# A change to a kernel

A Trainium2 kernel in raw Bass. Each change is traced through the code before it is run; then its result is given, and at the end why.

## The inputs

From the reference program:

~~~python
kernel_name = 'mk_decoder_preln_d1_seqx_r8_5eba38'
~~~

The reference program's inputs, by name, type and shape:

~~~text
x: float32 [2, 256, 512]
ctx_4096: float32 [2, 512, 512]
L0_attn_norm_w: float32 [512]
L0_attn_in_proj_w: float32 [18560, 512]
L0_attn_conv_w: float32 [10240, 4]
L0_attn_conv_b: float32 [10240]
L0_attn_dt_bias: float32 [128]
L0_attn_A_log: float32 [128]
L0_attn_Dp: float32 [128]
L0_attn_gnorm_w: float32 [8192]
L0_attn_out_proj_w: float32 [512, 8192]
L0_xattn_x1_scale: float32 [1]
L0_xattn_x1_zp: float32 [1]
L0_xattn_x2_scale: float32 [1]
L0_xattn_x2_zp: float32 [1]
L0_ffn_W: float32 [512, 512]
L0_ffn_b: float32 [512]
L0_ffn_A: float32 [512, 32]
L0_ffn_Bmat: float32 [32, 512]
L0_ffn_LiMEs: float32 [8, 32]
~~~

## The kernel

This version passes the check below. Parts that the changes do not touch are left out, as marked.

~~~python
import concourse.bass as bass
from concourse import mybir
from contextlib import ExitStack
D = 512
B, S = 2, 256
T = B * S
P = 128
TT = T // P
KT = D // P
HEADS, HD, GROUPS = 128, 64, 8
INNER = HEADS * HD
PAIRS = INNER // P
PPG = PAIRS // GROUPS
TAPS = 4
W_IN = 2 * KT * P
W_ALL = W_IN + D
N_PAR = 8
W_ROW = W_ALL + N_PAR
BC_W = 2 * KT * P
BC_ROW = BC_W + 2 * (TAPS + 1)
CTX = 512
EXPERTS, RANK = 8, 32
GATE = RANK + EXPERTS
MJ = S + P
EPS, EPS_RMS, EPS_G = 1e-5, 1e-5, 1e-5
CENTRE = 128.0
ROUND = 1.5 * 2.0 ** 23
OUT_SCALE = 16.0 / RANK
WARM_UP = 40
EARLY = 92
NEVER = -3.0e38
def late(count):
    return not isinstance(count, int) or count > 0
def build(nc, x_d, ctx_d, wdt_d, dtpar_d, normw_d, wmain_d, wbc_d, quant_d, wffn_d, ffnb_d,
          gate_d, bmat_d, limes_d, limest_d, out_d):
    f32, f32r, bf16 = mybir.dt.float32, mybir.dt.float32r, mybir.dt.bfloat16
    ALU, ACT, AX = mybir.AluOpType, mybir.ActivationFunctionType, mybir.AxisListType
    ds = bass.ds
    with ExitStack() as ctx:
        def sb(name, shape, dt=f32):
            return ctx.enter_context(nc.sbuf_tensor(name, shape, dt))
        def sem(name):
            return ctx.enter_context(nc.semaphore(name))
        cs_dram = nc.dram_tensor("cs_rows", [HEADS, T], f32).ap()
# ... lines 45 to 52 left out
        wout_hi = sb("wout_hi", [P, 4, D], f32r)
# ... lines 54 to 123 left out
        def ctxq(n):
            return ctx_raw[:, n - 1, :].bitcast(bf16)[:, 0:D] if n else ctx_first[:]
        def wffn(k, lower):
            if k < 2:
                return (wbc_lo if lower else wbc_hi)[:, k * D:(k + 1) * D]
            return (wffn_lo if lower else wffn_hi)[:, (k - 2) * D:(k - 1) * D]
        ps_out = ctx.enter_context(nc.psum_tensor("ps_out", [P, TT, D], f32))
        ps_h = ctx.enter_context(nc.psum_tensor("ps_h", [P, T], f32))
        ps_z = ctx.enter_context(nc.psum_tensor("ps_z", [P, T], f32))
        ps_y = ctx.enter_context(nc.psum_tensor("ps_y", [P, T], f32))
        ps_t = ctx.enter_context(nc.psum_tensor("ps_t", [P, T], f32))
# ... lines 135 to 143 left out
        pe_hid, pe_gate, pe_bc, pe_cb = sem("pe_hid"), sem("pe_gate"), sem("pe_bc"), sem("pe_cb")
        pe_tr, pe_y, pe_out, pe_ss = sem("pe_tr"), sem("pe_y"), sem("pe_out"), sem("pe_ss")
        act_tap, act_hid, act_gate = sem("act_tap"), sem("act_hid"), sem("act_gate")
        act_tapbc, act_bc, act_exp = sem("act_tapbc"), sem("act_bc"), sem("act_exp")
        act_yhi, act_sq = sem("act_yhi"), sem("act_sq")
        dve_conv, dve_convbc, dve_hiddt = sem("dve_conv"), sem("dve_convbc"), sem("dve_hiddt")
        low_win, low_wout, low_wbc, dve_cb = sem("low_win"), sem("low_wout"), sem("low_wbc"), sem("dve_cb")
        dve_m, dve_v, dve_yg, dve_ylo = sem("dve_m"), sem("dve_v"), sem("dve_yg"), sem("dve_ylo")
        dve_ms, dve_acc = sem("dve_ms"), sem("dve_acc")
        hi_win, pool_wout, hi_wbc = sem("hi_win"), sem("pool_wout"), sem("hi_wbc")
        pool_own, pool_sel = sem("pool_own"), sem("pool_sel")
        pool_sq, pool_rstd = sem("pool_sq"), sem("pool_rstd")
        act_ctx, dve_ctx, dve_half = sem("act_ctx"), sem("dve_ctx"), sem("dve_half")
# ... lines 157 to 166 left out
        def slots(eng, slot):
            for k in range(PPG):
                slot(eng, k, 0, k, True, False)
            with eng.Fori(1, GROUPS - 1) as g:
                for k in range(PPG):
                    slot(eng, PPG * g + k, g, k, False, False)
            for k in range(PPG):
                slot(eng, PPG * (GROUPS - 1) + k, GROUPS - 1, k, False, True)
        block = ctx.enter_context(nc.Block())
        @block.sync
        def _(eng):
# ... lines 178 to 183 left out
            for r in range(4):
                eng.dma_start(w_raw[:, r, :], wmain_d[r]).then_inc(w_in[r], 16)
            eng.dma_start(qpar[:], quant_d.rearrange("a n -> (a n)").partition_broadcast(P)).then_inc(qpar_in, 16)
            eng.dma_start(ctx_raw[:], ctx_d.rearrange("b (k p) d -> p (b k) d", p=P)).then_inc(ctx_in, 16)
            eng.wait_ge(pre_dve, DVE_CS)
            eng.dma_start(cs_dram, csT).then_inc(cs_out, 16)
            eng.wait_ge(cs_out, 16)
            def slot(eng, s, g, k, first, last):
                r = k % 4
                if not (first and k < 4):
                    if late(s - 3):
                        eng.wait_ge(dve_ylo, s - 3)
                    eng.dma_start(w_raw[:, r, :], wmain_d[s]).then_inc(w_in[r], 16)
                if first and k == 1:
                    eng.wait_ge(pre_pe, PE_TOK)
                if late(s - 1):
                    eng.wait_ge(act_exp, s - 1)
                for b in range(B):
                    eng.dma_start(csx[:, k % 2, b, :, 0:S],
                                  cs_dram[ds(2 * s, 2), b * S:(b + 1) * S].unsqueeze(0).broadcast_to([P, 2, S])
                                  ).then_inc(csx_in[k % 2], 16)
                if first and k == 4:
                    eng.dma_start(biasb[:], ffnb_d.rearrange("a n -> (a n)").partition_broadcast(P)).then_inc(ffn_in, 16)
                    eng.dma_start(gate_raw[:], gate_d).then_inc(ffn_in, 16)
                    eng.dma_start(limes[:], limes_d).then_inc(ffn_in, 16)
                    eng.dma_start(limesT[:], limest_d).then_inc(ffn_in, 16)
                if k == 1:
                    eng.wait_ge(act_bc, 2 * g + 2)
                    if last:
                        eng.dma_start(bc_raw[:, 0:BC_W], wffn_d[:, 0:2 * D]).then_inc(bc_in, 16)
                    else:
                        eng.dma_start(bc_raw[:], wbc_d[g + 1]).then_inc(bc_in, 16)
                if last and k == 6:
                    eng.wait_ge(low_wbc, GROUPS + 1)
                    eng.dma_start(bc_raw[:, 0:BC_W], wffn_d[:, 2 * D:]).then_inc(bc_in, 16)
            slots(eng, slot)
            eng.wait_ge(pe_ss, GROUPS)
            eng.dma_start(bmat, bmat_d).then_inc(bmat_in, 16)
            for t in range(TT):
# ... lines 223 to 226 left out
        def _(eng):
# ... lines 228 to 233 left out
            eng.tensor_tensor(rstd[:], ms[:], half_neg[:], ALU.pow).then_inc(pre_pool, 1)
            def split_in(r4, r2):
                eng.tensor_scalar(win_hi[:, r2, :], w_raw[:, r4, 0:W_IN], 1.0, 0.0, ALU.mult,
                                  ALU.add).then_inc(hi_win, 1)
            def split_out(r4):
                eng.tensor_scalar(wout_hi[:, r4, :], w_raw[:, r4, W_IN:W_ALL], 1.0, 0.0,
                                  ALU.mult, ALU.add).then_inc(pool_wout, 1)
            def lower_in(r4, r2, n):
                eng.wait_ge(hi_win, n)
                eng.tensor_tensor(win_lo[:, r2, :], w_raw[:, r4, 0:W_IN], win_hi[:, r2, :].bitcast(f32),
                                  ALU.subtract).then_inc(low_win, 1)
            def lower_out(r4, n):
                eng.wait_ge(pool_wout, n)
                eng.tensor_tensor(wout_lo[:, r4, :], w_raw[:, r4, W_IN:W_ALL], wout_hi[:, r4, :].bitcast(f32),
                                  ALU.subtract).then_inc(low_wout, 1)
            def lower_bc(n):
                eng.wait_ge(hi_wbc, n)
                eng.tensor_tensor(wbc_lo[:], bc_raw[:, 0:BC_W], wbc_hi[:].bitcast(f32),
                                  ALU.subtract).then_inc(low_wbc, 1)
            eng.wait_ge(w_in[0], 16)
            lower_bc(1)
            lower_in(0, 0, 1)
            split_out(0)
            lower_out(0, 1)
            for t in range(TT):
                eng.wait_ge(pre_dve, DVE_RES)
                eng.wait_ge(pre_pe, KT)
                eng.tensor_scalar(acc[:, t, :], acc[:, t, :], resid[:, 0, t:t + 1], resid[:, 1, t:t + 1], ALU.mult,
                                  ALU.add).then_inc(pre_pool, 1)
            eng.wait_ge(w_in[1], 16)
            split_in(1, 1)
            split_out(1)
            lower_in(1, 1, 2)
            lower_out(1, 2)
            def own_sums(s, r2):
                eng.tensor_copy(cs_own[:, r2], cs_tok[:, :, ds(2 * s, 2)]).then_inc(pool_own, 1)
            never = eng.to_reg(NEVER)
            def select(r2):
                blocks = csx[:, r2].rearrange("p b h m -> p (b h) m")
                for to, at in ((0, 0), (S, P)):
                    eng.affine_select(out=blocks[:, :, to:to + P], in_=blocks[:, :, at:at + P],
                                      compare_op=ALU.is_ge, fill=never, base=0, pattern=[[0, 2 * B], [1, P]],
                                      channel_multiplier=-1).then_inc(pool_sel, 1)
            eng.wait_ge(pre_act, ACT_TOK)
            own_sums(0, 0)
            eng.wait_ge(csx_in[0], 32)
            select(0)
            def slot(eng, s, g, k, first, last):
                r2, r4 = k % 2, k % 4
                n4 = (k + 1) % 4
                if first and k == 0:
                    own_sums(1, 1)
                    eng.wait_ge(csx_in[1], 32)
                    select(1)
                    return
                if k == 2 and not first:
                    eng.wait_ge(dve_ms, g)
                    eng.tensor_tensor(rstd[:], ms[:], half_neg[:], ALU.pow).then_inc(pool_rstd, 1)
                if not (last and k == PPG - 1):
                    eng.wait_ge(w_in[n4], 16 * (2 * g + (k + 1) // 4 + 1))
                    if late(s):
                        eng.wait_ge(pe_gate, s)
                    if late(s - 2):
                        eng.wait_ge(pe_out, s - 2)
                if k == 4:
                    eng.wait_ge(bc_in, 16 * (g + 2))
                    eng.wait_ge(pe_bc, 2 * g + 2)
                if not (last and k == PPG - 1):
                    if late(s):
                        eng.wait_ge(act_exp, s)
                    own_sums(s + 1, 1 - r2)
                if not (last and k == PPG - 1):
                    split_in(n4, (k + 1) % 2)
                    split_out(n4)
                    eng.wait_ge(csx_in[1 - r2], 32 * (4 * g + (k + 1) // 2 + 1))
                    lower_in(n4, (k + 1) % 2, s + 2)
                    select(1 - r2)
                    lower_out(n4, s + 2)
                if k == 4:
                    eng.tensor_scalar(wbc_hi[:], bc_raw[:, 0:BC_W], 1.0, 0.0, ALU.mult, ALU.add).then_inc(hi_wbc, 1)
                    lower_bc(g + 2)
                sum_squares(s, g, k, first)
            def sum_squares(s, g, k, first):
                n = (k - 2) % PPG
                gs = g if k >= 2 else g - 1
                if n == 0 or (first and k < 2):
                    return
                eng.wait_ge(act_sq, s - 1)
                if n == 1:
                    if late(gs):
                        eng.wait_ge(pe_ss, gs)
                    eng.tensor_tensor(sqacc[:], sq[:, 0, :], sq[:, 1, :], ALU.add).then_inc(pool_sq, 1)
                else:
                    eng.wait_ge(pool_sq, (PPG - 1) * gs + n - 1)
                    eng.tensor_tensor(sqacc[:], sqacc[:], sq[:, n % 2, :], ALU.add).then_inc(pool_sq, 1)
            slots(eng, slot)
            sum_squares(PAIRS, GROUPS, 0, False)
            eng.wait_ge(dve_ms, GROUPS)
            eng.tensor_tensor(rstd[:, 0:1], ms[:, 0:1], half_neg[:, 0:1], ALU.pow).then_inc(pool_rstd, 1)
            eng.tensor_tensor(rstd[:, 1:TT], ms[:, 1:TT], half_neg[:, 1:TT], ALU.pow).then_inc(pool_rstd, 1)
            def root(r, t):
                eng.wait_ge(ln_var, TT * r + t + 1)
                eng.tensor_tensor(lnr[:, r, t:t + 1], lnv[:, r, t:t + 1], half_neg[:, 0:1],
                                  ALU.pow).then_inc(ln_root, 1)
            def add_bias(t):
                eng.wait_ge(ffn_in, 64)
                eng.wait_ge(ln_out, t + 1)
                eng.tensor_tensor(acc[:, t, :], acc[:, t, :], biasb[:], ALU.add).then_inc(bias_add, 1)
            for r in range(2):
                for t in range(TT):
# ... lines 344 to 347 left out
        def _(eng):
# ... lines 349 to 370 left out
            def tap_bc(which, g, bank, out):
                base = BC_W + which * (TAPS + 1)
                eng.wait_ge(pe_bc, 2 * g + which + 1)
                if late(2 * g):
                    eng.wait_ge(act_bc, 2 * g + which)
                eng.activation(out, bank[:], ACT.Identity, bias=bc_raw[:, base + TAPS:base + TAPS + 1],
                               scale=bc_raw[:, base + TAPS - 1:base + TAPS]).then_inc(act_tapbc, 1)
            def silu_bc(which, g, src):
                eng.wait_ge(dve_convbc, 6 * g + 3 * which + 3)
                if late(2 * g):
                    eng.wait_ge(pe_cb, 2 * g)
                eng.activation(bcT[:, which, :], src, ACT.Silu).then_inc(act_bc, 1)
            def tap(s, g, k):
                r4 = k % 4
                eng.wait_ge(pe_hid, s + 1)
                eng.wait_ge(w_in[r4], 16 * (2 * g + k // 4 + 1))
                if late(s):
                    eng.wait_ge(act_hid, s)
                eng.activation(conv[:], ps_h[:], ACT.Identity, bias=w_raw[:, r4, W_ALL + 4:W_ALL + 5],
                               scale=w_raw[:, r4, W_ALL + 3:W_ALL + 4]).then_inc(act_tap, 1)
            eng.wait_ge(pre_dve, DVE_ONEP)
            eng.activation(logs, onep, ACT.Ln).then_inc(pre_act, 1)
# ... lines 393 to 396 left out
            def slot(eng, s, g, k, first, last):
                if k == 0 and first:
# ... lines 399 to 403 left out
                    silu_bc(1, g, gate[:, 1, :])
                    hidden(s, k)
                    gates(s, k)
                    decays(s, k)
                    return
                if first and k == 1:
                    tap(s, g, k)
                    decays(s, k)
                    scale_context(0)
                    hidden(s, k)
                    gates(s, k)
                    return
                decays(s, k, 0)
                finish_y(s, g, k, first)
                decays(s, k, 1)
                if k == PPG - 1 and not last:
                    tap_bc(0, g + 1, ps_z, conv_bc[:])
                if k == 0:
                    tap_bc(1, g, ps_z, conv_bc[:])
                tap(s, g, k)
                if first:
                    scale_context(k - 1)
                if last and k == 4:
                    scale_context(PPG - 1)
                if k == PPG - 1 and not last:
                    silu_bc(0, g + 1, conv_bc[:])
                if k == 0:
                    silu_bc(1, g, conv_bc[:])
                hidden(s, k)
                gates(s, k)
            def decays(s, k, part=None):
                r2 = k % 2
                if part != 1:
                    eng.wait_ge(pool_own, s + 1)
                    eng.wait_ge(pool_sel, 2 * s + 2)
                    if late(s - 1):
                        eng.wait_ge(pe_y, s - 1)
                for b in range(B) if part is None else (part,):
                    for h in range(2):
                        for t, lo, n in ((2 * b, 0, S), (2 * b + 1, S, P)):
                            done = eng.activation(decay[:, r2, b, h, lo:lo + n], csx[:, r2, b, h, lo:lo + n],
                                                  ACT.Exp, bias=cs_own[:, r2, t, h:h + 1])
                if part != 0:
                    done.then_inc(act_exp, 1)
            def hidden(s, k):
                eng.wait_ge(dve_conv, 3 * s + 3)
                if late(s - 1):
                    eng.wait_ge(dve_v, s - 1)
                eng.activation(hidT[:, k % 2, :], conv[:], ACT.Silu).then_inc(act_hid, 1)
            def gates(s, k):
                eng.wait_ge(pe_gate, s + 1)
                if late(s - 1):
                    eng.wait_ge(dve_yg, s - 1)
                eng.activation(gate[:, k % 2, :], ps_z[:], ACT.Silu).then_inc(act_gate, 1)
            def scale_context(k):
                if k == 0:
                    eng.wait_ge(ctx_in, 16)
                    eng.wait_ge(dve_half, 11)
                eng.activation(ctx_raw[:, k, :], ctx_raw[:, k, :], ACT.Identity, bias=qpar[:, 3:4],
                               scale=qinv[:, 1:2]).then_inc(act_ctx, 1)
            def finish_y(s, g, k, first):
                q2, q4 = k % 2, (k - 2) % 4
                eng.wait_ge(dve_yg, s - 1)
                if late(s - 3):
                    eng.wait_ge(pe_out, s - 3)
                eng.activation(y_hi[:, q2, :], yg[:, q2, :], ACT.Copy,
                               scale=w_raw[:, q4, W_ALL + 6:W_ALL + 7]).then_inc(act_yhi, 1)
                if not (first and k < 4):
                    gs, ks = (g, k - 4) if k >= 4 else (g - 1, k - 4 + PPG)
                    eng.wait_ge(pool_sq, (PPG - 1) * gs + max(ks, 1))
                eng.activation(sq[:, q2, :], yg[:, q2, :], ACT.Square).then_inc(act_sq, 1)
            slots(eng, slot)
            eng.wait_ge(bc_in, 16 * (GROUPS + 2))
            eng.activation(wffn_hi[:], bc_raw[:, 0:BC_W], ACT.Copy).then_inc(ffn_split, 1)
            eng.wait_ge(ffn_in, 64)
            eng.activation(gate_hi[:], gate_raw[:], ACT.Copy).then_inc(gate_split, 1)
            finish_y(PAIRS, GROUPS, 0, False)
            finish_y(PAIRS + 1, GROUPS, 1, False)
            def column_sums(b):
                eng.wait_ge(c_mm, b + 1)
                eng.wait_ge(act_exp, PAIRS)
                eng.activation(ctxsum[0:1, b, :], work[2 + b][0:1, :], ACT.Identity, bias=qcon[0:1, 3:4],
                               scale=qcon[0:1, 0:1]).then_inc(c_sum, 1)
            def scaled(t):
                eng.wait_ge(q_shift, t + 1)
                eng.wait_ge(act_exp, PAIRS)
                eng.activation(qscaled[:, t, :], acc[:, t, :], ACT.Relu, bias=shiftq[:, t:t + 1],
                               scale=lnr[:, 0, t:t + 1]).then_inc(q_scaled, 1)
            def centred(t):
                eng.wait_ge(q_whole, t + 1)
                eng.wait_ge(dve_yg, PAIRS)
                eng.activation(qround[:, t, :], qscaled[:, t, :], ACT.Identity, bias=unround[:]).then_inc(q_round, 1)
            def q_turned(t):
                eng.wait_ge(q_tr, t + 1)
                eng.wait_ge(dve_v, PAIRS)
                eng.activation(qT[:, t, :], ps_out[:, t, :].bitcast(bf16)[:, 0:D], ACT.Copy).then_inc(q_copy, 1)
            def row_sums(t):
                eng.wait_ge(x_mm, t + 1)
                eng.activation(rowsum[:, t:t + 1], ps_out[:, t, D // 2:D // 2 + 1], ACT.Copy,
                               scale=qcon[:, 5:6]).then_inc(r_sum, 1)
            def n_upper(t):
                eng.wait_ge(n_tr, t + 1)
                eng.activation(xT_hi[:, t, :], ps_out[:, t, :], ACT.Copy).then_inc(n_hi, 1)
            def gate_copy(t):
                eng.wait_ge(g_mm, t + 1)
                eng.activation(zh[:, t * P:(t + 1) * P], ps_out[0:GATE, t, 0:P], ACT.Copy).then_inc(g_copy, 1)
# ... lines 510 to 535 left out
            eng.wait_ge(bmat_in, 16)
            eng.wait_ge(dve_ylo, PAIRS)
            eng.wait_ge(out_tile, TT)
            eng.activation(bst[0:RANK, :], bmat, ACT.Copy).then_inc(bst_done, 1)
# ... lines 540 to 550 left out
        def _(eng):
            n_pre = [0]
            def pre(ins):
                n_pre[0] += 1
                ins.then_inc(pre_dve, 1)
# ... lines 556 to 578 left out
            eng.wait_ge(pre_pool, POOL_RSTD)
            pre(eng.tensor_scalar(resid[:, 0, :], rstd[:], 1.0, None, ALU.add))
            pre(eng.scalar_tensor_tensor(out=resid[:, 1, :], in0=mv[:, :, 0], scalar=-1.0, in1=rstd[:],
                                         op0=ALU.mult, op1=ALU.mult))
# ... lines 583 to 590 left out
            eng.wait_ge(pre_act, ACT_SIZE + 1)
            pre(eng.tensor_scalar(onep, expo, 1.0, None, ALU.add))
            assert n_pre[0] == DVE_ONEP
            eng.wait_ge(pre_dve, n_pre[0])
            pre(eng.scalar_tensor_tensor(out=rest, in0=onep, scalar=-1.0, in1=expo, op0=ALU.add, op1=ALU.subtract))
            def convolve(out, src, w, done, count):
                src_b = src.rearrange("p (b t) -> p b t", b=B)
                out_b = out.rearrange("p (b t) -> p b t", b=B)
                for n, back in enumerate((1, 2, 3)):
                    if n:
                        eng.wait_ge(done, count + n)
                    eng.scalar_tensor_tensor(out=out_b[:, :, back:], in0=src_b[:, :, 0:S - back],
                                             scalar=w[:, TAPS - 1 - back:TAPS - back], in1=out_b[:, :, back:],
                                             op0=ALU.mult, op1=ALU.add).then_inc(done, 1)
            def conv_group(which, g, bank, out):
                base = BC_W + which * (TAPS + 1)
                eng.wait_ge(act_tapbc, 2 * g + which + 1)
                convolve(out, bank[:], bc_raw[:, base:base + TAPS], dve_convbc, 6 * g + 3 * which)
# ... lines 609 to 615 left out
            pre(eng.tensor_scalar(expo, dtT, negA[:], -1.0, ALU.mult, ALU.mult))
            eng.wait_ge(pre_dve, n_pre[0])
            for b in range(B):
                pre(eng.tensor_tensor_scan(csT[:, b * S:(b + 1) * S], onesT[:, b * S:(b + 1) * S],
                                           expo[:, b * S:(b + 1) * S], 0.0, ALU.mult, ALU.add))
            assert n_pre[0] == DVE_CS
            conv_group(0, 0, ps_z, conv_bc[:])
            def slot(eng, s, g, k, first, last):
                if not (first and k < 2):
                    combine(s, k)
                if not (first and k == 0):
                    scale_hidden(s, k)
                if k == 2 and not first:
                    add_group(g - 1)
                if not (first and k == 0):
                    mask(s, g, k)
                if not (first and k < 2):
                    lower_y(s, k)
                if k == PPG - 1 and not last:
                    conv_group(0, g + 1, ps_z, conv_bc[:])
                if k == 0 and not first:
                    conv_group(1, g, ps_z, conv_bc[:])
                conv_hidden(s, k)
                if k == 0 and first:
                    conv_group(1, g, ps_y, gate[:, 1, :])
                if k == 0:
                    if late(s):
                        eng.wait_ge(dve_m, s)
                    eng.wait_ge(pe_cb, 2 * g + 1)
                    eng.tensor_copy(cbm[:, 1, :], ps_h[:, 0:MJ]).then_inc(dve_cb, 1)
                    eng.wait_ge(pe_cb, 2 * g + 2)
                    eng.tensor_copy(cbm[:, 0, :], ps_t[:, 0:MJ]).then_inc(dve_cb, 1)
                if k == 1 and not first:
                    mean_squares(g - 1)
                if first and k == 0:
                    constants()
                if first and k >= 2:
                    quantise_context(k - 2)
                if first and k == PPG - 1:
                    eng.wait_ge(pre_pool, POOL_RSTD + TT)
                if last and k in (4, 5):
                    quantise_context(k + 2)
            def mask(s, g, k):
                eng.wait_ge(act_exp, s)
                if k == 1:
                    eng.wait_ge(dve_cb, 2 * g + 2)
                q2 = (k - 1) % 2
                eng.tensor_tensor(decay[:, q2], decay[:, q2], cbm[:].unsqueeze(2).broadcast_to([P, B, 2, MJ]),
                                  ALU.mult).then_inc(dve_m, 1)
            def conv_hidden(s, k):
                eng.wait_ge(act_tap, s + 1)
                convolve(conv[:], ps_h[:], w_raw[:, k % 4, W_ALL:W_ALL + TAPS], dve_conv, 3 * s)
            def constants():
                eng.tensor_copy(identb[:], ident[:]).then_inc(dve_half, 1)
                eng.wait_ge(qpar_in, 16)
                for n in range(2):
                    eng.reciprocal(qinv[:, n:n + 1], qpar[:, 2 * n:2 * n + 1]).then_inc(dve_half, 1)
                    eng.tensor_scalar(qcon[:, n:n + 1], qpar[:, 2 * n + 1:2 * n + 2], -1.0, CENTRE, ALU.mult,
                                      ALU.add).then_inc(dve_half, 1)
                eng.tensor_tensor(qcon[:, 2:3], qpar[:, 0:1], qpar[:, 2:3], ALU.mult).then_inc(dve_half, 1)
                eng.tensor_tensor(qcon[:, 4:5], qpar[:, 0:1], qpar[:, 0:1], ALU.mult).then_inc(dve_half, 1)
                eng.memset(unround[:], -(ROUND + CENTRE)).then_inc(dve_half, 1)
                eng.memset(onesf[:], 1.0).then_inc(dve_half, 1)
                eng.wait_ge(dve_half, 9)
                eng.tensor_scalar(qcon[:, 3:4], qcon[:, 0:1], qcon[:, 1:2], float(CTX), ALU.mult,
                                  ALU.mult).then_inc(dve_half, 1)
                eng.tensor_tensor(qcon[:, 5:6], qcon[:, 1:2], qcon[:, 2:3], ALU.mult).then_inc(dve_half, 1)
            def quantise_context(k):
                x = ctx_raw[:, k, :]
                eng.wait_ge(act_ctx, k + 1)
                eng.tensor_scalar(x, x, 0.0, 255.0, ALU.max, ALU.min).then_inc(dve_ctx, 1)
                eng.wait_ge(dve_ctx, 2 * k + 1)
                eng.tensor_scalar(ctxq(k), x, ROUND, -(ROUND + CENTRE), ALU.add, ALU.add).then_inc(dve_ctx, 1)
            def scale_hidden(s, k):
                q2 = (k - 1) % 2
                eng.wait_ge(pe_tr, s)
                if late(s - 2):
                    eng.wait_ge(pe_y, s - 2)
                own = dt_tok[:, :, ds(2 * (s - 1), 2)].unsqueeze(3).broadcast_to([P, TT, 2, HD])
                eng.tensor_tensor(hid_dt[:, q2].rearrange("p t (h c) -> p t h c", h=2),
                                  ps_t[:].rearrange("p (t h c) -> p t h c", t=TT, h=2), own,
                                  ALU.mult).then_inc(dve_hiddt, 1)
            def combine(s, k):
                q2, q4 = k % 2, (k - 2) % 4
                eng.wait_ge(pe_y, s - 1)
                eng.wait_ge(act_hid, s - 1)
                if late(s - 2):
                    eng.wait_ge(dve_yg, s - 2)
                eng.scalar_tensor_tensor(out=v[:], in0=hidT[:, q2, :], scalar=w_raw[:, q4, W_ALL + 5:W_ALL + 6],
                                         in1=ps_y[:], op0=ALU.mult, op1=ALU.add).then_inc(dve_v, 1)
                eng.wait_ge(act_gate, s - 1)
                if late(s - 3):
                    eng.wait_ge(dve_ylo, s - 3)
                eng.wait_ge(dve_v, s - 1)
                eng.tensor_tensor(yg[:, q2, :], v[:], gate[:, q2, :], ALU.mult).then_inc(dve_yg, 1)
            def lower_y(s, k):
                q2, q4 = k % 2, (k - 2) % 4
                eng.wait_ge(act_yhi, s - 1)
                eng.scalar_tensor_tensor(out=y_lo[:, q2, :], in0=yg[:, q2, :],
                                         scalar=w_raw[:, q4, W_ALL + 6:W_ALL + 7],
                                         in1=y_hi[:, q2, :].bitcast(f32), op0=ALU.mult,
                                         op1=ALU.subtract).then_inc(dve_ylo, 1)
            def mean_squares(g):
                eng.wait_ge(pe_ss, g + 1)
                eng.tensor_scalar(ms[:], ps_t[:, 0:TT], 1.0 / (INNER // GROUPS), EPS_G, ALU.mult,
                                  ALU.add).then_inc(dve_ms, 1)
            def add_group(g):
                eng.wait_ge(pool_rstd, g + 1)
                eng.wait_ge(pe_out, PPG * (g + 1))
                for t in range(TT):
                    add_tile(t)
            def add_tile(t):
                eng.scalar_tensor_tensor(out=acc[:, t, :], in0=ps_out[:, t, :], scalar=rstd[:, t:t + 1],
                                         in1=acc[:, t, :], op0=ALU.mult, op1=ALU.add).then_inc(dve_acc, 1)
# ... lines 730 to 737 left out
            eng.tensor_tensor(wffn_lo[:], bc_raw[:, 0:BC_W], wffn_hi[:].bitcast(f32), ALU.subtract).then_inc(ffn_low, 1)
            eng.wait_ge(pe_ss, GROUPS)
            eng.tensor_reduce(ms[:], ps_h[:, 0:2 * TT].rearrange("p (n t) -> p t n", t=TT), AX.X, ALU.add).then_inc(dve_half, 1)
            eng.wait_ge(dve_half, 12)
            eng.tensor_scalar(ms[:], ms[:], 1.0 / (INNER // GROUPS), EPS_G, ALU.mult, ALU.add).then_inc(dve_ms, 1)
            eng.wait_ge(gate_split, 1)
            eng.tensor_tensor(gate_lo[:], gate_raw[:], gate_hi[:].bitcast(f32), ALU.subtract).then_inc(gate_low, 1)
            def last_group(t):
                eng.wait_ge(out_tile, t + 1)
                eng.wait_ge(pool_rstd, GROUPS + min(t, 1))
                add_tile(t)
                eng.wait_ge(dve_acc, TT * (GROUPS - 1) + t + 1)
            def moments(r, t):
                eng.bn_stats(stats[:, t, :], acc[:, t, :]).then_inc(ln_step, 1)
            def spread(r, t):
                eng.wait_ge(ln_step, 2 * (TT * r + t) + 1)
                eng.bn_aggr(mv[:, t, :], stats[:, t, :]).then_inc(ln_step, 1)
                eng.wait_ge(ln_step, 2 * (TT * r + t) + 2)
                eng.tensor_scalar(lnv[:, r, t:t + 1], mv[:, t, 1:2], EPS, None if r else qcon[:, 4:5], ALU.add,
                                  *(() if r else (ALU.mult,))).then_inc(ln_var, 1)
            def offset(t):
                eng.wait_ge(ln_root, t + 1)
                eng.scalar_tensor_tensor(out=shiftq[:, t:t + 1], in0=mv[:, t, 0:1], scalar=lnr[:, 0, t:t + 1],
                                         in1=qpar[:, 1:2], op0=ALU.mult, op1=ALU.subtract,
                                         reverse1=True).then_inc(q_shift, 1)
            def whole(t):
                eng.wait_ge(q_scaled, t + 1)
                eng.tensor_scalar(qscaled[:, t, :], qscaled[:, t, :], 255.0, ROUND, ALU.min, ALU.add).then_inc(q_whole, 1)
            def cross(t):
                eng.wait_ge(x_mm, t + 1)
                eng.scalar_tensor_tensor(out=acc[:, t, :], in0=work[t][:], scalar=qcon[:, 2:3],
                                         in1=acc[:, t, :], op0=ALU.mult, op1=ALU.add).then_inc(x_add, 1)
                eng.wait_ge(x_add, t + 1)
                moments(1, t)
                spread(1, t)
            def norm(t):
                eng.wait_ge(ln_root, TT + t + 1)
                eng.tensor_scalar(normed[:, t, :], acc[:, t, :], mv[:, t, 0:1], lnr[:, 1, t:t + 1],
                                  ALU.subtract, ALU.mult).then_inc(ln_out, 1)
            def n_lower(t):
                eng.wait_ge(n_hi, t + 1)
                eng.tensor_tensor(xT_lo[:, t, :], ps_out[:, t, :], xT_hi[:, t, :].bitcast(f32),
                                  ALU.subtract).then_inc(n_lo, 1)
# ... lines 781 to 813 left out
            def mix(ins):
                n_mix[0] += 1
                ins.then_inc(mix_dve, 1)
            def settle():
                eng.wait_ge(mix_dve, n_mix[0])
# ... lines 819 to 887 left out
        def _(eng):
            mm = nc.tensor.matmul
            def tr(out, src, n=P):
                return nc.tensor.transpose(out, src, ident[:n, :n])
            def keep_up(bank, n):
                for _ in range(n):
                    mm(bank[:, 0:P], identb[:], identb[:], start=True, stop=True)
# ... lines 895 to 898 left out
            for t in range(TT):
                if t % 2:
                    eng.wait_ge(pre_act, 1 + t // 2 + 1)
                else:
                    eng.wait_ge(pre_dve, DVE_H - 1 + t // 2)
                for k in range(KT):
# ... lines 905 to 907 left out
            def project(out, w_hi, w_lo, done):
                n = 0
                for w, h in ((w_hi, hT_hi), (w_hi, hT_lo), (w_lo, hT_hi)):
                    for k in range(KT):
                        last = mm(out, w[:, k * P:(k + 1) * P], h[:, k, :], start=n == 0, stop=n == 3 * KT - 1)
                        n += 1
                last.then_inc(done, 1)
            eng.wait_ge(pre_dve, DVE_NMR)
            for k in range(KT):
                eng.wait_ge(pre_act, ACT_HT + k + 1)
                mm(ps_t[:], wdt_hi[:, k * P:(k + 1) * P], hT_hi[:, k, :], start=k == 0, stop=False)
                mm(ps_t[:], wdt_lo[:, k * P:(k + 1) * P], hT_hi[:, k, :], start=False, stop=False)
            for k in range(KT):
                eng.wait_ge(pre_dve, DVE_RES + k + 1)
                last = mm(ps_t[:], wdt_hi[:, k * P:(k + 1) * P], hT_lo[:, k, :], start=False, stop=k == KT - 1)
            last.then_inc(pre_pe, 1)
            eng.wait_ge(low_wbc, 1)
            project(ps_z[:], wbc_hi[:, 0:KT * P], wbc_lo[:, 0:KT * P], pe_bc)
            def start_up():
                project(ps_y[:], wbc_hi[:, KT * P:], wbc_lo[:, KT * P:], pe_bc)
                eng.wait_ge(pre_dve, DVE_CS)
                for n, src in enumerate((dtT, csT)):
                    for t in range(TT):
                        last = tr(ps_out[:, n, t * P:(t + 1) * P], src[:, t * P:(t + 1) * P])
                    last.then_inc(pre_pe, 1)
            def slot(eng, s, g, k, first, last):
                r2 = k % 2
                turned = k == 0 or k == PPG - 1 and not last
                eng.wait_ge(low_win, s + 1)
                if late(3 * s):
                    eng.wait_ge(dve_conv, 3 * s)
                if k == 1:
                    eng.wait_ge(dve_cb, 2 * g + 1)
                project(ps_h[:], win_hi[:, r2, 0:KT * P], win_lo[:, r2, 0:KT * P], pe_hid)
                if first and k == 0:
                    start_up()
                if turned and not (first and k == 0):
                    project_out(s, g, k)
                if late(s):
                    eng.wait_ge(act_gate, s)
                if k == 0:
                    eng.wait_ge(dve_convbc, 3 if first else 6 * g + 6)
                if k == PPG - 1 and not last:
                    eng.wait_ge(dve_convbc, 6 * (g + 1) + 3)
                project(ps_z[:], win_hi[:, r2, KT * P:], win_lo[:, r2, KT * P:], pe_gate)
                if not turned and not (first and k < 2):
                    project_out(s, g, k)
                if k == 0:
                    products_of_bc(s, g)
                if k == 1 and not first:
                    sum_channels(s, g - 1)
                if not (first and k == 0):
                    scan_heads(s, k)
                eng.wait_ge(act_hid, s + 1)
                if k == 0:
                    eng.wait_ge(dve_cb, 2 * g + 2)
                if k == 1 and not first:
                    eng.wait_ge(dve_ms, g)
                for t in range(TT):
                    done = tr(ps_t[:, t * P:(t + 1) * P], hidT[:, r2, t * P:(t + 1) * P])
                done.then_inc(pe_tr, 1)
                if k >= PPG - 2 and not last:
                    which = k - (PPG - 2)
                    eng.wait_ge(low_wbc, g + 2)
                    eng.wait_ge(act_gate, s + 1)
                    project(ps_z[:], wbc_hi[:, which * KT * P:(which + 1) * KT * P],
                            wbc_lo[:, which * KT * P:(which + 1) * KT * P], pe_bc)
            def products_of_bc(s, g):
                eng.wait_ge(act_bc, 2 * g + 2)
                eng.wait_ge(dve_conv, 3 * s + 3)
                if late(s):
                    eng.wait_ge(dve_hiddt, s)
                for b, bank in ((1, ps_h), (0, ps_t)):
                    q = b * S
                    mm(bank[:, 0:S], bcT[:, 0, q:q + P], bcT[:, 1, q:q + S], start=True, stop=True)
                    mm(bank[:, S:MJ], bcT[:, 0, q + P:q + S], bcT[:, 1, q + P:q + S], start=True,
                       stop=True).then_inc(pe_cb, 1)
            def scan_heads(s, k):
                q2 = (k - 1) % 2
                eng.wait_ge(dve_hiddt, s)
                eng.wait_ge(dve_m, s)
                if late(s - 1):
                    eng.wait_ge(dve_v, s - 1)
                for b in range(B):
                    for src, lo, n in ((2 * b, 0, S), (2 * b + 1, S, P)):
                        for h in range(2):
                            done = mm(ps_y[h * HD:(h + 1) * HD, (b + 1) * S - n:(b + 1) * S],
                                      hid_dt[:, q2, src, h * HD:(h + 1) * HD], decay[:, q2, b, h, lo:lo + n],
                                      start=lo == 0, stop=lo > 0)
                done.then_inc(pe_y, 1)
            def project_out(s, g, k):
                pair, q2, q4 = (k - 2) % PPG, (k - 2) % 2, (k - 2) % 4
                eng.wait_ge(dve_ylo, s - 1)
                for t in range(TT):
                    if k == 2 and late(TT * g):
                        eng.wait_ge(dve_acc, TT * (g - 1) + t + 1)
                    for n, (y, w) in enumerate(((y_hi, wout_hi), (y_hi, wout_lo), (y_lo, wout_hi))):
                        done = mm(ps_out[:, t, :], y[:, q2, t * P:(t + 1) * P], w[:, q4, :],
                                  start=pair == 0 and n == 0, stop=pair == PPG - 1 and n == 2)
                done.then_inc(pe_out, 1)
            def sum_channels(s, g):
                eng.wait_ge(pool_sq, (PPG - 1) * (g + 1))
                eng.wait_ge(dve_hiddt, s)
                for t in range(TT):
                    done = mm(ps_t[:, t:t + 1], sqacc[:, t * P:(t + 1) * P], ones[:], start=True, stop=True)
                done.then_inc(pe_ss, 1)
            slots(eng, slot)
            scan_heads(PAIRS, 0)
            project_out(PAIRS, GROUPS, 0)
            eng.wait_ge(pool_sq, (PPG - 1) * GROUPS - 1)
            eng.wait_ge(dve_conv, 3 * PAIRS)
            for t in range(TT):
                mm(ps_h[:, t:t + 1], sqacc[:, t * P:(t + 1) * P], ones[:], start=True, stop=True)
            eng.wait_ge(act_sq, PAIRS)
            for t in range(TT):
                done = mm(ps_h[:, TT + t:TT + t + 1], sq[:, (PAIRS - 1) % 2, t * P:(t + 1) * P], ones[:],
                          start=True, stop=True)
            done.then_inc(pe_ss, 1)
            eng.wait_ge(low_wout, PAIRS)
            eng.wait_ge(dve_ylo, PAIRS)
            last2, last4 = (PAIRS - 1) % 2, (PAIRS - 1) % 4
            for t in range(TT):
                mm(ps_out[:, t, :], y_hi[:, last2, t * P:(t + 1) * P], wout_hi[:, last4, :], start=False, stop=False)
                mm(ps_out[:, t, :], y_hi[:, last2, t * P:(t + 1) * P], wout_lo[:, last4, :], start=False, stop=False)
                mm(ps_out[:, t, :], y_lo[:, last2, t * P:(t + 1) * P], wout_hi[:, last4, :], start=False,
                   stop=True).then_inc(out_tile, 1)
            eng.wait_ge(dve_ctx, 2 * PPG)
            eng.wait_ge(dve_v, PAIRS)
            eng.wait_ge(dve_hiddt, PAIRS)
            for b in range(B):
                for k in range(KT):
                    done = mm(work[2 + b][:], onesb[:], ctxq(b * KT + k), start=k == 0, stop=k == KT - 1)
                done.then_inc(c_mm, 1)
            def products(out, lower, upper, t, passes=(0, 1, 2)):
                for n in passes:
                    x, part = ((xT_hi, upper), (xT_hi, lower), (xT_lo, upper))[n]
                    for k in range(KT):
                        mm(out, x[:, t, k * P:(k + 1) * P], part(k), start=n == 0 and k == 0,
                           stop=n == 2 and k == KT - 1)
            def turn_rounded(t):
                eng.wait_ge(q_round, t + 1)
                eng.wait_ge(dve_acc, TT * (GROUPS - 1) + t + 1)
                bank = ps_out[:, t, :].bitcast(bf16)
                for k in range(KT):
                    done = nc.tensor.transpose(bank[:, k * P:(k + 1) * P], qround[:, t, k * P:(k + 1) * P], identb[:])
                done.then_inc(q_tr, 1)
            def cross(t):
                mm(work[t][:], onesf[0:1, :], ctxsum[0:1, t // 2, :], start=True, stop=False)
                eng.wait_ge(q_copy, t + 1)
                for k in range(KT):
                    turned = qT[:, t, k * P:(k + 1) * P]
                    mm(work[t][:], turned, ctxq(t // 2 * KT + k), start=False, stop=k == KT - 1)
                    done = mm(ps_out[:, t, D // 2:D // 2 + 1], turned, onesb[:, 0:1], start=k == 0, stop=k == KT - 1)
                done.then_inc(x_mm, 1)
            def turn_normed(t):
                eng.wait_ge(ln_out, t + 1)
                eng.wait_ge(r_sum, t + 1)
                for k in range(KT):
                    done = tr(ps_out[:, t, k * P:(k + 1) * P], normed[:, t, k * P:(k + 1) * P])
                done.then_inc(n_tr, 1)
            def gate_columns(t):
                eng.wait_ge(n_lo, t + 1)
                eng.wait_ge(gate_low, 1)
                n = 0
                for w, x in ((gate_hi, xT_hi), (gate_hi, xT_lo), (gate_lo, xT_hi)):
                    for k in range(KT):
                        done = mm(ps_out[0:GATE, t, 0:P], w[:, k, :], x[:, t, k * P:(k + 1) * P], start=n == 0,
                                  stop=n == 3 * KT - 1)
                        n += 1
                done.then_inc(g_mm, 1)
            def ffn(t, passes=(0, 1, 2)):
                eng.wait_ge(x_add, t + 1)
                eng.wait_ge(ffn_low, 1)
                eng.wait_ge(low_wbc, GROUPS + 1)
                products(work[t][:], lambda k: wffn(k, True), lambda k: wffn(k, False), t, passes)
            spare = work[3]
# ... lines 1084 to 1137 left out
DVE_VAR = 4 + 2 * TT + 2
DVE_NMR = DVE_VAR + 2
DVE_H = DVE_NMR + TT // 2
DVE_RES = DVE_H + 2
DVE_HT = DVE_RES + KT
DVE_ONEP = DVE_HT + 2
DVE_CS = DVE_ONEP + 4 + B
ACT_HT = 1 + TT // 2
ACT_SIZE = ACT_HT + KT + 2
ACT_TOK = ACT_SIZE + 4
POOL_LNR = 3
POOL_RSTD = POOL_LNR + 1
PE_DT = KT + 1
PE_TOK = PE_DT + 2
MIX_ABS = 3
MIX_SCALES = MIX_ABS + 4
MIX_LOGITS = MIX_SCALES + 3
MIX_THRESH = MIX_LOGITS + 3 + B + 1
MIX_WT = MIX_THRESH + 7
MIX_ZP = MIX_WT + 1
# ... lines 1158 to 1160 left out
    def by_width(w):
        return w.T.reshape(KT, P, -1).transpose(1, 0, 2)
# ... lines 1163 to 1201 left out
def kernel(**inputs):
# ... lines 1203 to 1208 left out
    for name, a in lay_out(inputs).items():
        a = np.ascontiguousarray(a)
        arrays[f"in_{name}"] = a
        args.append(nc.dram_tensor(f"in_{name}", a.shape, mb.dt.from_np(a.dtype), kind="ExternalInput").ap())
    args.append(nc.dram_tensor("out_x", (B, S, D), mb.dt.float32, kind="ExternalOutput").ap())
# ... lines 1214 to 1217 left out
~~~

## The check

Each version is built for the chip and then run in the instruction-level simulator with its race detector on. The run must end, and the outputs must be finite and agree with the reference within bounds. A version can fail by a data race, a semaphore race, a deadlock, NaN or inf, wrong values, a read of memory that it has not written, or a refusal by the build. The simulator fills memory that was never written with NaN and refuses most reads of bytes that still belong to an earlier tile.

## Change 1, to the kernel above

~~~diff
--- before.py
+++ after.py
@@ -193,6 +193,7 @@
                 if not (first and k < 4):
                     if late(s - 3):
                         eng.wait_ge(dve_ylo, s - 3)
+                        eng.wait_ge(low_wout, s - 3)
                     eng.dma_start(w_raw[:, r, :], wmain_d[s]).then_inc(w_in[r], 16)
                 if first and k == 1:
                     eng.wait_ge(pre_pe, PE_TOK)
@@ -262,9 +263,7 @@
                                   ALU.add).then_inc(pre_pool, 1)
             eng.wait_ge(w_in[1], 16)
             split_in(1, 1)
-            split_out(1)
             lower_in(1, 1, 2)
-            lower_out(1, 2)
             def own_sums(s, r2):
                 eng.tensor_copy(cs_own[:, r2], cs_tok[:, :, ds(2 * s, 2)]).then_inc(pool_own, 1)
             never = eng.to_reg(NEVER)
@@ -286,15 +285,15 @@
                     eng.wait_ge(csx_in[1], 32)
                     select(1)
                     return
-                if k == 2 and not first:
+                if k == 3 and not first:
                     eng.wait_ge(dve_ms, g)
                     eng.tensor_tensor(rstd[:], ms[:], half_neg[:], ALU.pow).then_inc(pool_rstd, 1)
                 if not (last and k == PPG - 1):
                     eng.wait_ge(w_in[n4], 16 * (2 * g + (k + 1) // 4 + 1))
                     if late(s):
                         eng.wait_ge(pe_gate, s)
-                    if late(s - 2):
-                        eng.wait_ge(pe_out, s - 2)
+                if late(s - 3):
+                    eng.wait_ge(pe_out, s - 3)
                 if k == 4:
                     eng.wait_ge(bc_in, 16 * (g + 2))
                     eng.wait_ge(pe_bc, 2 * g + 2)
@@ -302,23 +301,23 @@
                     if late(s):
                         eng.wait_ge(act_exp, s)
                     own_sums(s + 1, 1 - r2)
+                sum_squares(s, g, k, first)
                 if not (last and k == PPG - 1):
                     split_in(n4, (k + 1) % 2)
-                    split_out(n4)
                     eng.wait_ge(csx_in[1 - r2], 32 * (4 * g + (k + 1) // 2 + 1))
                     lower_in(n4, (k + 1) % 2, s + 2)
                     select(1 - r2)
-                    lower_out(n4, s + 2)
+                split_out(r4)
+                lower_out(r4, s + 1)
                 if k == 4:
                     eng.tensor_scalar(wbc_hi[:], bc_raw[:, 0:BC_W], 1.0, 0.0, ALU.mult, ALU.add).then_inc(hi_wbc, 1)
                     lower_bc(g + 2)
-                sum_squares(s, g, k, first)
             def sum_squares(s, g, k, first):
-                n = (k - 2) % PPG
-                gs = g if k >= 2 else g - 1
-                if n == 0 or (first and k < 2):
+                n = (k - 3) % PPG
+                gs = g if k >= 3 else g - 1
+                if n == 0 or (first and k < 3):
                     return
-                eng.wait_ge(act_sq, s - 1)
+                eng.wait_ge(act_sq, s - 2)
                 if n == 1:
                     if late(gs):
                         eng.wait_ge(pe_ss, gs)
@@ -328,6 +327,7 @@
                     eng.tensor_tensor(sqacc[:], sqacc[:], sq[:, n % 2, :], ALU.add).then_inc(pool_sq, 1)
             slots(eng, slot)
             sum_squares(PAIRS, GROUPS, 0, False)
+            sum_squares(PAIRS + 1, GROUPS, 1, False)
             eng.wait_ge(dve_ms, GROUPS)
             eng.tensor_tensor(rstd[:, 0:1], ms[:, 0:1], half_neg[:, 0:1], ALU.pow).then_inc(pool_rstd, 1)
             eng.tensor_tensor(rstd[:, 1:TT], ms[:, 1:TT], half_neg[:, 1:TT], ALU.pow).then_inc(pool_rstd, 1)
@@ -413,14 +413,13 @@
                     hidden(s, k)
                     gates(s, k)
                     return
-                decays(s, k, 0)
-                finish_y(s, g, k, first)
-                decays(s, k, 1)
+                decays(s, k)
                 if k == PPG - 1 and not last:
                     tap_bc(0, g + 1, ps_z, conv_bc[:])
                 if k == 0:
                     tap_bc(1, g, ps_z, conv_bc[:])
                 tap(s, g, k)
+                finish_y(s, g, k, first)
                 if first:
                     scale_context(k - 1)
                 if last and k == 4:
@@ -431,20 +430,18 @@
                     silu_bc(1, g, conv_bc[:])
                 hidden(s, k)
                 gates(s, k)
-            def decays(s, k, part=None):
+            def decays(s, k):
                 r2 = k % 2
-                if part != 1:
-                    eng.wait_ge(pool_own, s + 1)
-                    eng.wait_ge(pool_sel, 2 * s + 2)
-                    if late(s - 1):
-                        eng.wait_ge(pe_y, s - 1)
-                for b in range(B) if part is None else (part,):
+                eng.wait_ge(pool_own, s + 1)
+                eng.wait_ge(pool_sel, 2 * s + 2)
+                if late(s - 1):
+                    eng.wait_ge(pe_y, s - 1)
+                for b in range(B):
                     for h in range(2):
                         for t, lo, n in ((2 * b, 0, S), (2 * b + 1, S, P)):
                             done = eng.activation(decay[:, r2, b, h, lo:lo + n], csx[:, r2, b, h, lo:lo + n],
                                                   ACT.Exp, bias=cs_own[:, r2, t, h:h + 1])
-                if part != 0:
-                    done.then_inc(act_exp, 1)
+                done.then_inc(act_exp, 1)
             def hidden(s, k):
                 eng.wait_ge(dve_conv, 3 * s + 3)
                 if late(s - 1):
@@ -625,17 +622,17 @@
                     combine(s, k)
                 if not (first and k == 0):
                     scale_hidden(s, k)
-                if k == 2 and not first:
+                if k == 3 and not first:
                     add_group(g - 1)
                 if not (first and k == 0):
                     mask(s, g, k)
-                if not (first and k < 2):
-                    lower_y(s, k)
                 if k == PPG - 1 and not last:
                     conv_group(0, g + 1, ps_z, conv_bc[:])
                 if k == 0 and not first:
                     conv_group(1, g, ps_z, conv_bc[:])
                 conv_hidden(s, k)
+                if not (first and k < 2):
+                    lower_y(s, k)
                 if k == 0 and first:
                     conv_group(1, g, ps_y, gate[:, 1, :])
                 if k == 0:
@@ -645,7 +642,7 @@
                     eng.tensor_copy(cbm[:, 1, :], ps_h[:, 0:MJ]).then_inc(dve_cb, 1)
                     eng.wait_ge(pe_cb, 2 * g + 2)
                     eng.tensor_copy(cbm[:, 0, :], ps_t[:, 0:MJ]).then_inc(dve_cb, 1)
-                if k == 1 and not first:
+                if k == 2 and not first:
                     mean_squares(g - 1)
                 if first and k == 0:
                     constants()
@@ -950,18 +947,18 @@
                 if k == PPG - 1 and not last:
                     eng.wait_ge(dve_convbc, 6 * (g + 1) + 3)
                 project(ps_z[:], win_hi[:, r2, KT * P:], win_lo[:, r2, KT * P:], pe_gate)
-                if not turned and not (first and k < 2):
+                if not turned and not (first and k < 3):
                     project_out(s, g, k)
                 if k == 0:
                     products_of_bc(s, g)
-                if k == 1 and not first:
+                if k == 2 and not first:
                     sum_channels(s, g - 1)
                 if not (first and k == 0):
                     scan_heads(s, k)
                 eng.wait_ge(act_hid, s + 1)
                 if k == 0:
                     eng.wait_ge(dve_cb, 2 * g + 2)
-                if k == 1 and not first:
+                if k == 2 and not first:
                     eng.wait_ge(dve_ms, g)
                 for t in range(TT):
                     done = tr(ps_t[:, t * P:(t + 1) * P], hidT[:, r2, t * P:(t + 1) * P])
@@ -996,10 +993,10 @@
                                       start=lo == 0, stop=lo > 0)
                 done.then_inc(pe_y, 1)
             def project_out(s, g, k):
-                pair, q2, q4 = (k - 2) % PPG, (k - 2) % 2, (k - 2) % 4
-                eng.wait_ge(dve_ylo, s - 1)
+                pair, q2, q4 = (k - 3) % PPG, (k - 3) % 2, (k - 3) % 4
+                eng.wait_ge(dve_ylo, s - 2)
                 for t in range(TT):
-                    if k == 2 and late(TT * g):
+                    if k == 3 and late(TT * g):
                         eng.wait_ge(dve_acc, TT * (g - 1) + t + 1)
                     for n, (y, w) in enumerate(((y_hi, wout_hi), (y_hi, wout_lo), (y_lo, wout_hi))):
                         done = mm(ps_out[:, t, :], y[:, q2, t * P:(t + 1) * P], w[:, q4, :],
@@ -1012,8 +1009,9 @@
                     done = mm(ps_t[:, t:t + 1], sqacc[:, t * P:(t + 1) * P], ones[:], start=True, stop=True)
                 done.then_inc(pe_ss, 1)
             slots(eng, slot)
+            project_out(PAIRS, GROUPS, 0)
             scan_heads(PAIRS, 0)
-            project_out(PAIRS, GROUPS, 0)
+            project_out(PAIRS + 1, GROUPS, 1)
             eng.wait_ge(pool_sq, (PPG - 1) * GROUPS - 1)
             eng.wait_ge(dve_conv, 3 * PAIRS)
             for t in range(TT):
~~~

### Trace

1. Hunks in order.
- Sync: `eng.wait_ge(low_wout, s - 3)` is added before the `w_raw` reload.
- Pool preamble: `split_out(1)` and `lower_out(1, 2)` go.
- Pool slot: the `rstd` power moves from k=2 to k=3. `pe_out` is now waited at s-3, in every slot from 4 on. `sum_squares` moves ahead of the splits. `split_out(r4)`/`lower_out(r4, s + 1)` now handle pair s, after `select`.
- `sum_squares`: one slot later (pair s-3), with one more call after the loop.
- ACT: `decays` is whole again; `finish_y` follows `tap`.
- DVE: `add_group` at k=3, `lower_y` after `conv_hidden`, `mean_squares` at k=2.
- PE: `project_out` takes pair s-3, `sum_channels` moves to k=2, and the tail calls `project_out(PAIRS)`, `scan_heads`, `project_out(PAIRS + 1)`.

2. Is `w_raw` reloaded too early? Slot s overwrites pair s-4's ring entry. That pair's last Pool reader is now `lower_out(r4, s + 1)` in Pool slot s-4, which brings `low_wout` to s-3. The added wait is exactly that. DVE's last read of the row (`lower_y`, column W_ALL+6) gives `dve_ylo` s-3, still waited. For s=4 the value is 1, from the preamble's `lower_out(0, 1)`. Closed.

3. Is every pair split once? Pair 0 is in the preamble. Pool slot 0 returns early. Slot 1 does r4=1 with count 2, slot 2 does pair 2, and slot 63 does pair 63 because the lines are unconditional. `low_wout` ends at 64 and `pool_wout` matches n=s+1. Overwriting `wout_hi[r4]` kills pair s-4. Its reader `project_out` runs in PE slot s-1 and brings `pe_out` to s-3, the new wait. This closes too.

4. `sum_squares`: at slot s, pair s-3 has index n=(k-3)%8. ACT wrote it in slot s-1 at `sq[(k-1)%2]`, which is n%2. `act_sq` s-2 counts it. For ACT overwriting pair s-4, `(PPG - 1) * gs + max(ks, 1)` is met in Pool slot s-1, or for ks=0 (k=4) in Pool slot s. That Pool step needs `act_sq` s-2, `act_exp` s, `pe_gate` s, `pe_bc` 2g+2 and `pe_ss` g, none of which lies behind ACT's `finish_y` of slot s. The tail calls give n=5 then n=6, bringing `pool_sq` to 55, which is the PE's `(PPG - 1) * GROUPS - 1`. No cycle.

5. Group end, g=1 (slots 8 to 11). `sum_channels` at slot 10 waits `pool_sq` 7, produced by n=7 in Pool slot 10; that slot first needs `pe_out` 7, from PE slot 9. PE then waits `dve_ms` 1. DVE reaches `mean_squares` after `conv_hidden` and `lower_y`, and both need only ACT's `tap(10)` and the `y_hi` copy of `finish_y(10)`. Pool raises `rstd` at slot 11. `add_group(0)` at DVE slot 11 waits `pe_out` 8, reached in PE slot 10 (pair 7). `project_out` at k=3 waits `dve_acc` t+1. The order is free of a loop.

6. `y_hi`, `y_lo`, `yg`. `finish_y(s)` overwrites pair s-4's `y_hi` after `pe_out` s-3. `lower_y` follows through `act_yhi`. `combine(s)` overwrites `yg` of pair s-4; ACT's Square of it sits in `finish_y(s-2)`, before `hidden(s-2)`, and `act_hid` s-1 is waited. Ordered.

7. What orders PE's read of `wout_hi`/`wout_lo` after Pool writes them? `project_out` itself waits only `dve_ylo` s-2. Inside the slots the order comes from `eng.wait_ge(low_win, s + 1)`, raised by `lower_in` in Pool slot s-1. Pair s-3's `lower_out` is in Pool slot s-3, earlier on that queue. At s=3 and s=34 this holds; at s=63 pair 60 is covered.

8. Tail. `project_out(PAIRS, GROUPS, 0)` reads pair 61 at q4=(0-3)%4=1; Pool wrote it in slot 61, before slot 62's `lower_in(…, 64)`, and PE waited `low_win` 64 in slot 63. Covered.

9. `project_out(PAIRS + 1, GROUPS, 1)` reads pair 62, q4=(1-3)%4=2. Pool writes it in slot 62 as `split_out(2)`, `lower_out(2, 63)`. In that slot the order is now `split_in`, `lower_in` (`low_win` 64), `select` (`pool_sel` 128), then these two. So `low_win` 64 and `pool_sel` 128 both precede the writes and prove nothing about them. The first explicit `eng.wait_ge(low_wout, PAIRS)` on PE comes after this call.

10. Does another path carry the order? The call waits `dve_ylo` 63, raised by `lower_y(PAIRS)`, which waits `act_yhi` 63, raised by the first activation of `finish_y(PAIRS)`. ACT's earlier Pool waits are `pool_own` 64 and `pool_sel` 128 (before the writes) and, in `finish_y(63)`, `pool_sq` 49+3=52. That is n=3 in Pool slot 62, and `sum_squares` there was moved ahead of `split_out`. The next one, `pool_sq` 53, from Pool slot 63, is waited in `finish_y(PAIRS)` only after `act_yhi` has been issued, so it orders `act_sq` 63, not `act_yhi` 63.

11. Other candidates: Sync's `low_wout` at s=63 is 60. `bc_in` 160 rests on `low_wbc` 9, Pool slot 60. `scan_heads(PAIRS)` needs `dve_m` 64, `dve_hiddt` 64 and `dve_v` 63, which go back to `act_exp` 64 and `pe_tr`, hence again to `pool_sel` 128. `pool_rstd` 7 is from Pool slot 59. The PE's `pool_sq` 55 wait stands after the call. DVE's tail (lines 730 to 737) is left out; its printed calls give no Pool wait beyond slot 62 before `dve_ylo` 63.

12. In the version before, pair 62 was split in Pool slot 61, before slot 62's `lower_in`, and only pair 63 needed the explicit `low_wout` wait. The shift by one slot moved pair 62 out of the cover. In time Pool would normally finish long before, since ACT still runs all of slot 63; values would then come out right. But the engines synchronise only through semaphores, as the Trainium skill's architecture page says, so the write by Pool and the read by PE are unordered.

13. Remaining operands: no new operand kinds, and the PSUM banks are accessed by the same engines; `ps_t` at k=2 is guarded by `dve_hiddt` s before and `dve_ms` g after. No build refusal is in sight.

14. Weighing: the main loop's shifted counts agree and no deadlock appears. One fault stands: Pool's `split_out`/`lower_out` of pair 62 against PE's matmuls in `project_out(PAIRS + 1, …)`, on `wout_hi[:, 2, :]` and `wout_lo[:, 2, :]`. The forecast is a data race reported by the detector, with the left-out DVE tail as the remaining doubt.

Verdict before the run: it fails with a data race (chance of passing: 21 in 100).

### Result

The version failed with a data race.

~~~text
RaceCondition: Single-core race (core 0)
READ(wout_hi) without proper synchronization with prior op WRITE(wout_hi) which is Pool instruction #533, but this READ is only synchronized with Pool instructions through #532.
Prior Instruction I-927 :  PL TensorScalarPtr out=[dt.float32r@wout_hi_set+1024:[[2048, 128], [1, 512]]] in=[dt.float32@w_raw_set+4112:[[6176, 128], [1, 512]], 1, 0] op0=AluOpType.mult reverse0=False op1=AluOpType.add reverse1=False apply_transpose=False is_tensor_scalar_addr=False is_scalar_tensor_tensor=False is_tensor_tensor_scan=False negate_second_output=False  update:S[pool_wout]++1
Current Instruction I-4561 :  PE Matmult wait:S[dve_ylo]>=63 out=[dt.float32@ps_out_set:[[2048, 128], [1, 512]]] in=[dt.float32r@wout_hi_set+1024:[[2048, 128], [1, 512]], dt.float32r@y_hi_set:[[1024, 128], [1, 128]]] start_tensor_calc=False stop_tensor_calc=False tile_size=(128, 128) tile_position=(0, 0) 
~~~

## Trying a fix

Step 9 found this fault: Pool #533 is pair 62's `split_out(2)`, I-4561 its PE reader, and `dve_ylo>=63` covers only through #532. PE must wait `low_wout` 63 before `project_out(PAIRS + 1, GROUPS, 1)`, covering both halves; the other calls have `low_win` or the later `low_wout` 64.

~~~diff
--- before.py
+++ after.py
@@ -1012,4 +1012,5 @@
             project_out(PAIRS, GROUPS, 0)
             scan_heads(PAIRS, 0)
+            eng.wait_ge(low_wout, PAIRS - 1)
             project_out(PAIRS + 1, GROUPS, 1)
             eng.wait_ge(pool_sq, (PPG - 1) * GROUPS - 1)
~~~

`low_wout` reaches 63 only after pair 62's `lower_out`, which itself follows `split_out` through `pool_wout`, so both `wout_hi` and `wout_lo` are ordered. The increment to 64 comes later on Pool and cannot race with this wait. Pool slot 62 needs only `pe_out` 59 and other counts already raised, so no cycle appears. The main risk is a second fault in the tail, parts of which are left out. Chance of passing: 85 in 100.

The patched version passed the check.

The run confirms the cure: the race on `wout_hi` is gone and no second fault showed. The patched version was not run on a chip. The same wait covers `wout_lo`, which the message did not name. It keeps every line of the change and orders slightly more than is needed: the first matmul of the call reads only `wout_hi`, yet now waits for `lower_out` as well.

## Why change 1 failed

The deciding rule is in the Trainium skill's architecture overview: engines synchronise only through semaphores, and unsynchronised access to the same memory is a real hazard.

In the passing kernel Pool split pair 62 in slot 61, before slot 62's `lower_in`, so the PE's `low_win` 64 wait in slot 63 covered it. The change puts the split behind that `lower_in`, so on a chip the PE could read stale weights (not run).

The trace in hindsight. Steps 9 and 10 decided it, and both hold: step 9 found the tail read whose Pool counts all come before the writes, and step 10 showed that `dve_ylo` 63 brings nothing later.

Steps 10 and 11 leaned on the left-out DVE tail; "through #532" settles that no hidden wait there covers the read. The timing remark in step 12 stays a guess. Two lists of waits are short: for the Pool step at k=4, step 4 leaves out `w_in`, `pe_out` s-3 and `bc_in`, and step 7 leaves out that `project_out` at k=3 also waits `dve_acc` from the second group on. Neither gap alters a conclusion. By the code the second buffer named in step 14, `wout_lo`, has the same gap as `wout_hi`. The pass of the patched version supports what the trace found on deadlock and reuse.

To carry over. When a write moves later on its queue, recheck every read of it, those of the epilogue included: a semaphore increment of a neighbouring instruction on the same queue that used to follow the write may now precede it.
